# Issue depth of the row gathers in the layer 0 and layer 3 edge phases

A Trainium2 kernel in raw Bass, reviewed for correctness before it was run.

## The reference

~~~python
import numpy as np
import jax
import jax.numpy as jnp
def _softmax(x, axis=-1):
    return jax.nn.softmax(x, axis=axis)
def _gelu(x):
    return jax.nn.gelu(x, approximate=True)
def _silu(x):
    return jax.nn.silu(x)
def _sigmoid(x):
    return jax.nn.sigmoid(x)
def _layernorm(x, axis=-1, eps=1e-05):
    m = jnp.mean(x, axis=axis, keepdims=True)
    v = jnp.var(x, axis=axis, keepdims=True)
    return (x - m) / jnp.sqrt(v + eps)
def _scatter_add(tgt, idx, src, axis=0):
    return tgt.at[idx].add(src)
def _segment_sum(src, seg, n):
    return jax.ops.segment_sum(src, seg, n)
kernel_name = 'mk_gnn_preln_d4_gnn_r8_056812'
def setup_inputs(seed: int=0):
    np.random.seed(seed)
    _w = jnp.asarray
    def _rec_inputs():
        import jax
        import jax.numpy as jnp
        _gk = jax.random.key(seed)
        x = -0.000202 + 1 * jax.random.normal(jax.random.fold_in(_gk, 1), (6250, 128), jnp.float32)
        src = jax.random.randint(jax.random.fold_in(_gk, 2), (100000,), 0, 6250, jnp.int32)
        dst = jnp.minimum((6250 * jax.random.uniform(jax.random.fold_in(_gk, 3), (100000,)) ** 2.0).astype(jnp.int32), 49999)
        _o = jnp.argsort(dst, stable=True)
        src = src[_o]
        dst = dst[_o]
        edge_type_4 = jax.random.randint(jax.random.fold_in(_gk, 13), (100000,), 0, 4, jnp.int32)
        edge_type_64 = jax.random.randint(jax.random.fold_in(_gk, 14), (100000,), 0, 64, jnp.int32)
        edge_weight1 = jax.random.uniform(jax.random.fold_in(_gk, 15), (100000, 1), jnp.float32, 0.0, 1)
        return (x, src, dst, edge_type_4, edge_type_64, edge_weight1)
    x, src, dst, edge_type_4, edge_type_64, edge_weight1 = _rec_inputs()
    def _L0_gnn_setup():
        import jax, jax.numpy as jnp
        import numpy as np
        N, E, H, T = (6250, 75000, 128, 4)
        LN_EPS = 1e-05
        key = jax.random.key(seed)
        ks = jax.random.split(key, 16)
        x = jax.random.normal(ks[0], (N, H), jnp.float32)
        edge_index = jax.random.randint(ks[1], (2, E), 0, N, dtype=jnp.int64)
        edge_type = jax.random.randint(ks[2], (E,), 0, T, dtype=jnp.int64)
        s1 = 1.0 / np.sqrt(2 * H).astype(np.float32)
        s2 = 1.0 / np.sqrt(H).astype(np.float32)
        W1 = jax.random.uniform(ks[3], (T, 2 * H, H), jnp.float32, -s1, s1)
        b1 = jax.random.uniform(ks[4], (T, H), jnp.float32, -s1, s1)
        W2 = jax.random.uniform(ks[5], (T, H, H), jnp.float32, -s2, s2)
        b2 = jax.random.uniform(ks[6], (T, H), jnp.float32, -s2, s2)
        attn_w = jax.random.uniform(ks[7], (T, 2 * H), jnp.float32, -s1, s1)
        attn_b = jax.random.uniform(ks[8], (T,), jnp.float32, -s1, s1)
        w_ih = jax.random.uniform(ks[9], (3 * H, H), jnp.float32, -s2, s2)
        w_hh = jax.random.uniform(ks[10], (3 * H, H), jnp.float32, -s2, s2)
        b_ih = jax.random.uniform(ks[11], (3 * H,), jnp.float32, -s2, s2)
        b_hh = jax.random.uniform(ks[12], (3 * H,), jnp.float32, -s2, s2)
        ln_gamma = jnp.ones((H,), jnp.float32)
        ln_beta = jnp.zeros((H,), jnp.float32)
        return dict(x=x, edge_index=edge_index, edge_type=edge_type, W1=W1, b1=b1, W2=W2, b2=b2, attn_w=attn_w, attn_b=attn_b, w_ih=w_ih, w_hh=w_hh, b_ih=b_ih, b_hh=b_hh, ln_gamma=ln_gamma, ln_beta=ln_beta)
    _L0_gnn_all = _L0_gnn_setup()
    _L0_gnn_in = {k: v for k, v in _L0_gnn_all.items() if k in ('W1', 'b1', 'W2', 'b2', 'attn_w', 'attn_b', 'w_ih', 'w_hh', 'b_ih', 'b_hh', 'ln_gamma', 'ln_beta')}
    del _L0_gnn_all
    def _L1_gnn_setup():
        import jax, jax.numpy as jnp
        import numpy as np
        N, D, DEG, DEPTH = (6250, 128, 32, 1)
        ALPHA = 0.5
        key = jax.random.key(seed)
        k1, k2, k3 = jax.random.split(key, 3)
        features = jax.random.normal(k1, (N, D), dtype=jnp.float32)
        rows = jnp.repeat(jnp.arange(N), DEG)
        offsets = jnp.arange(DEG) * (N // DEG)
        cols = (jnp.arange(N)[:, None] * 13 + offsets[None, :]) % N
        cols = jnp.sort(cols, axis=1).reshape(-1)
        adj_nei = jnp.stack([rows, cols], axis=0)
        bound = float(np.sqrt(6.0 / (D + 1)))
        high_atts = jax.random.uniform(k2, (DEPTH, D), minval=-bound, maxval=bound, dtype=jnp.float32)
        diff_atts = jax.random.uniform(k3, (DEPTH, D), minval=-bound, maxval=bound, dtype=jnp.float32)
        return {'features': features, 'adj_nei': adj_nei, 'high_atts': high_atts, 'diff_atts': diff_atts}
    _L1_gnn_all = _L1_gnn_setup()
    _L1_gnn_in = {k: v for k, v in _L1_gnn_all.items() if k in ('high_atts', 'diff_atts')}
    del _L1_gnn_all
    def _L2_gnn_setup():
        import jax, jax.numpy as jnp
        import numpy as np
        N_NODES = 12500
        N_EDGES = 200000
        IN_FEAT = 128
        OUT_FEAT = 128
        NUM_RELS = 64
        NUM_BASES = 8
        key = jax.random.key(seed)
        ks = jax.random.split(key, 8)
        x = jax.random.normal(ks[0], (N_NODES, IN_FEAT), dtype=jnp.float32)
        norm = jax.random.uniform(ks[1], (N_EDGES, 1), dtype=jnp.float32)
        weight = jax.random.normal(ks[2], (NUM_BASES, IN_FEAT, OUT_FEAT), dtype=jnp.float32) * 0.05
        w_comp = jax.random.normal(ks[3], (NUM_RELS, NUM_BASES), dtype=jnp.float32) * 0.3
        h_bias = jnp.zeros((OUT_FEAT,), dtype=jnp.float32)
        loop_weight = jax.random.normal(ks[4], (IN_FEAT, OUT_FEAT), dtype=jnp.float32) * 0.05
        src = jax.random.randint(ks[5], (N_EDGES,), 0, N_NODES, dtype=jnp.int64)
        dst = jax.random.randint(ks[6], (N_EDGES,), 0, N_NODES, dtype=jnp.int64)
        etypes = jax.random.randint(ks[7], (N_EDGES,), 0, NUM_RELS, dtype=jnp.int64)
        return {'x': x, 'norm': norm, 'weight': weight, 'w_comp': w_comp, 'h_bias': h_bias, 'loop_weight': loop_weight, 'src': src, 'dst': dst, 'etypes': etypes}
    _L2_gnn_all = _L2_gnn_setup()
    _L2_gnn_in = {k: v for k, v in _L2_gnn_all.items() if k in ('weight', 'w_comp', 'h_bias', 'loop_weight')}
    del _L2_gnn_all
    def _L3_gnn_setup():
        import jax, jax.numpy as jnp
        import numpy as np
        N = 12500
        E = 200000
        D = 128
        def _gcn_conv(x, W, b, src, dst, norm, num_nodes):
            h = x @ W
            msg = h[src] * norm[:, None]
            out = jax.ops.segment_sum(msg, dst, num_segments=num_nodes)
            return out + b
        key = jax.random.key(seed)
        ks = jax.random.split(key, 8)
        x = jax.random.normal(ks[0], (N, D), dtype=jnp.float32)
        edge_index = jax.random.randint(ks[1], (2, E), 0, N, dtype=jnp.int32)
        s = 1.0 / np.sqrt(D)
        W1 = jax.random.normal(ks[2], (D, D), dtype=jnp.float32) * s
        W2 = jax.random.normal(ks[3], (D, D), dtype=jnp.float32) * s
        W3 = jax.random.normal(ks[4], (D, D), dtype=jnp.float32) * s
        b1 = jnp.zeros((D,), dtype=jnp.float32)
        b2 = jnp.zeros((D,), dtype=jnp.float32)
        b3 = jnp.zeros((D,), dtype=jnp.float32)
        return {'x': x, 'W1': W1, 'b1': b1, 'W2': W2, 'b2': b2, 'W3': W3, 'b3': b3, 'edge_index': edge_index}
    _L3_gnn_all = _L3_gnn_setup()
    _L3_gnn_in = {k: v for k, v in _L3_gnn_all.items() if k in ('W1', 'b1', 'W2', 'b2', 'W3', 'b3')}
    del _L3_gnn_all
    return {'x': x, 'src': src, 'dst': dst, 'edge_type_4': edge_type_4, 'edge_type_64': edge_type_64, 'edge_weight1': edge_weight1, 'L0_gnn_W1': _L0_gnn_in['W1'], 'L0_gnn_b1': _L0_gnn_in['b1'], 'L0_gnn_W2': _L0_gnn_in['W2'], 'L0_gnn_b2': _L0_gnn_in['b2'], 'L0_gnn_attn_w': _L0_gnn_in['attn_w'], 'L0_gnn_attn_b': _L0_gnn_in['attn_b'], 'L0_gnn_w_ih': _L0_gnn_in['w_ih'], 'L0_gnn_w_hh': _L0_gnn_in['w_hh'], 'L0_gnn_b_ih': _L0_gnn_in['b_ih'], 'L0_gnn_b_hh': _L0_gnn_in['b_hh'], 'L0_gnn_ln_gamma': _L0_gnn_in['ln_gamma'], 'L0_gnn_ln_beta': _L0_gnn_in['ln_beta'], 'L1_gnn_high_atts': _L1_gnn_in['high_atts'], 'L1_gnn_diff_atts': _L1_gnn_in['diff_atts'], 'L2_gnn_weight': _L2_gnn_in['weight'], 'L2_gnn_w_comp': _L2_gnn_in['w_comp'], 'L2_gnn_h_bias': _L2_gnn_in['h_bias'], 'L2_gnn_loop_weight': _L2_gnn_in['loop_weight'], 'L3_gnn_W1': _L3_gnn_in['W1'], 'L3_gnn_b1': _L3_gnn_in['b1'], 'L3_gnn_W2': _L3_gnn_in['W2'], 'L3_gnn_b2': _L3_gnn_in['b2'], 'L3_gnn_W3': _L3_gnn_in['W3'], 'L3_gnn_b3': _L3_gnn_in['b3']}
def reference(x, src, dst, edge_type_4, edge_type_64, edge_weight1, L0_gnn_W1, L0_gnn_b1, L0_gnn_W2, L0_gnn_b2, L0_gnn_attn_w, L0_gnn_attn_b, L0_gnn_w_ih, L0_gnn_w_hh, L0_gnn_b_ih, L0_gnn_b_hh, L0_gnn_ln_gamma, L0_gnn_ln_beta, L1_gnn_high_atts, L1_gnn_diff_atts, L2_gnn_weight, L2_gnn_w_comp, L2_gnn_h_bias, L2_gnn_loop_weight, L3_gnn_W1, L3_gnn_b1, L3_gnn_W2, L3_gnn_b2, L3_gnn_W3, L3_gnn_b3):
    import jax
    import jax.numpy as jnp
    def _L0_gnn_ref(x, edge_index, edge_type, W1, b1, W2, b2, attn_w, attn_b, w_ih, w_hh, b_ih, b_hh, ln_gamma, ln_beta):
        import jax, jax.numpy as jnp
        import numpy as np
        N, E, H, T = (6250, 75000, 128, 4)
        LN_EPS = 1e-05
        src, dst = (edge_index[0], edge_index[1])
        msg_in = jnp.concatenate([x[src], x[dst]], axis=1)
        n_types = W1.shape[0]
        msgs = jnp.zeros((msg_in.shape[0], W1.shape[2]), x.dtype)
        for t in range(n_types):
            h = jax.nn.relu(msg_in @ W1[t] + b1[t])
            m = h @ W2[t] + b2[t]
            score = jax.nn.sigmoid(msg_in @ attn_w[t] + attn_b[t])
            m = m * score[:, None]
            msgs = msgs + jnp.where((edge_type == t)[:, None], m, 0.0)
        agg = jnp.zeros_like(x).at[dst].add(msgs)
        Hd = x.shape[1]
        gi = agg @ w_ih.T + b_ih
        gh = x @ w_hh.T + b_hh
        r = jax.nn.sigmoid(gi[:, :Hd] + gh[:, :Hd])
        z = jax.nn.sigmoid(gi[:, Hd:2 * Hd] + gh[:, Hd:2 * Hd])
        n = jnp.tanh(gi[:, 2 * Hd:] + r * gh[:, 2 * Hd:])
        x_new = (1.0 - z) * n + z * x
        x_new = x_new + x
        mu = jnp.mean(x_new, axis=-1, keepdims=True)
        var = jnp.mean(jnp.square(x_new - mu), axis=-1, keepdims=True)
        return (x_new - mu) * jax.lax.rsqrt(var + LN_EPS) * ln_gamma + ln_beta
    def _L1_gnn_ref(features, adj_nei, high_atts, diff_atts):
        import jax, jax.numpy as jnp
        import numpy as np
        N, D, DEG, DEPTH = (6250, 128, 32, 1)
        ALPHA = 0.5
        n = features.shape[0]
        rows = adj_nei[0]
        cols = adj_nei[1]
        x = jnp.tanh(features)
        for l in range(high_atts.shape[0]):
            neighs = x[cols]
            score = neighs @ high_atts[l] - ALPHA * (neighs @ diff_atts[l])
            m = jax.ops.segment_max(score, rows, num_segments=n, indices_are_sorted=True)
            e = jnp.exp(score - m[rows])
            s = jax.ops.segment_sum(e, rows, num_segments=n, indices_are_sorted=True)
            att = e / s[rows]
            out = jax.ops.segment_sum(neighs * att[:, None], rows, num_segments=n, indices_are_sorted=True)
            x = jnp.tanh(out)
        return x
    def _L2_gnn_ref(x, norm, weight, w_comp, h_bias, loop_weight, src, dst, etypes):
        import jax, jax.numpy as jnp
        import numpy as np
        N_NODES = 12500
        N_EDGES = 200000
        IN_FEAT = 128
        OUT_FEAT = 128
        NUM_RELS = 64
        NUM_BASES = 8
        num_nodes = x.shape[0]
        num_bases = weight.shape[0]
        a = w_comp[etypes]
        z = x[src]
        msg = a[:, 0:1] * (z @ weight[0])
        for b in range(1, num_bases):
            msg = msg + a[:, b:b + 1] * (z @ weight[b])
        msg = msg * norm
        agg = jax.ops.segment_sum(msg, dst, num_segments=num_nodes)
        out = agg + h_bias + x @ loop_weight
        return jax.nn.relu(out)
    def _L3_gnn_ref(x, W1, b1, W2, b2, W3, b3, edge_index):
        import jax, jax.numpy as jnp
        import numpy as np
        N = 12500
        E = 200000
        D = 128
        def _gcn_conv(x, W, b, src, dst, norm, num_nodes):
            h = x @ W
            msg = h[src] * norm[:, None]
            out = jax.ops.segment_sum(msg, dst, num_segments=num_nodes)
            return out + b
        num_nodes = x.shape[0]
        loops = jnp.arange(num_nodes, dtype=edge_index.dtype)
        src = jnp.concatenate([edge_index[0], loops])
        dst = jnp.concatenate([edge_index[1], loops])
        deg = jax.ops.segment_sum(jnp.ones_like(dst, dtype=x.dtype), dst, num_segments=num_nodes)
        dis = jnp.where(deg > 0, jax.lax.rsqrt(deg), 0.0)
        norm = dis[src] * dis[dst]
        h = jax.nn.relu(_gcn_conv(x, W1, b1, src, dst, norm, num_nodes))
        h = jax.nn.relu(_gcn_conv(h, W2, b2, src, dst, norm, num_nodes))
        out = _gcn_conv(h, W3, b3, src, dst, norm, num_nodes)
        return out + x
    edge_index = jnp.stack([src, dst])
    h = jnp.maximum(_layernorm(x, axis=-1), 0.0)
    x = x + _L0_gnn_ref(h, edge_index, edge_type_4, L0_gnn_W1, L0_gnn_b1, L0_gnn_W2, L0_gnn_b2, L0_gnn_attn_w, L0_gnn_attn_b, L0_gnn_w_ih, L0_gnn_w_hh, L0_gnn_b_ih, L0_gnn_b_hh, L0_gnn_ln_gamma, L0_gnn_ln_beta)
    h = jnp.maximum(_layernorm(x, axis=-1), 0.0)
    x = x + _L1_gnn_ref(h, edge_index, L1_gnn_high_atts, L1_gnn_diff_atts)
    h = jnp.maximum(_layernorm(x, axis=-1), 0.0)
    x = x + _L2_gnn_ref(h, edge_weight1, L2_gnn_weight, L2_gnn_w_comp, L2_gnn_h_bias, L2_gnn_loop_weight, src, dst, edge_type_64)
    h = jnp.maximum(_layernorm(x, axis=-1), 0.0)
    x = x + _L3_gnn_ref(h, L3_gnn_W1, L3_gnn_b1, L3_gnn_W2, L3_gnn_b2, L3_gnn_W3, L3_gnn_b3, edge_index)
    return x
_drawn_inputs = setup_inputs
def setup_inputs(seed=0):
    import zlib
    import numpy as np
    out = dict(_drawn_inputs(seed))
    spreads = {'L0_gnn_ln_gamma': (1.0, 0.2),
     'L0_gnn_ln_beta': (0.0, 0.1),
     'L2_gnn_h_bias': (0.0, 0.296),
     'L3_gnn_b1': (0.0, 0.469),
     'L3_gnn_b2': (0.0, 0.291),
     'L3_gnn_b3': (0.0, 0.1)}
    factors = {'L0_gnn_b1': 6.501,
     'L0_gnn_attn_w': 4.303,
     'L0_gnn_attn_b': 44.163,
     'L0_gnn_b_ih': 4.19,
     'L0_gnn_b_hh': 7.21,
     'L1_gnn_diff_atts': 5.932}
    for name, (base, spread) in spreads.items():
        noise = np.random.default_rng([zlib.crc32(name.encode()), seed]).standard_normal(out[name].shape)
        drawn = base * np.exp(spread * noise) if base else spread * noise
        out[name] = jnp.asarray(drawn.astype(out[name].dtype))
    for name, factor in factors.items():
        out[name] = (out[name] * factor).astype(out[name].dtype)
    return out
~~~

## The kernel before

This version passed the check below.

Parts that the change does not touch are left out, as marked.

~~~python
import numpy as np
import concourse.bass as bass
from concourse import mybir
from contextlib import ExitStack
F32 = mybir.dt.float32
BF16 = mybir.dt.bfloat16
I32 = mybir.dt.int32
ALU = mybir.AluOpType
ACT = mybir.ActivationFunctionType
AX = mybir.AxisListType.X
ds = bass.ds
P = 128
N, E, H = 6250, 100000, 128
TYPES, RELS, BASES = 4, 64, 8
EPS = 1e-5
ALPHA = 0.5
LOWEST = -1e30
NW = -(-N // P) + 1
NP = NW * P
LASTW, LASTN = N // P, N % P
EC = -(-E // P)
LAST_EC = E - (P - 1) * EC
SPARE = EC - LAST_EC
G, R, R1 = 4, 4, 8
R3 = 8
R0 = 8
STEP = 32
TILES = -(-(-(-E // P) + NW) // STEP) * STEP
GROUPS = TILES // G
TP = TILES + STEP
SLOTS = P * TILES
DT = -(-EC // G) * G
DG = DT // G
SLOTS_D = P * DT
assert EC + NW - 1 <= TILES
BUCKETS = TYPES * NW
REAL = TYPES * (NW - 1)
CHUNK = REAL // 2
VG = -(-(EC + REAL - 1) // G)
VT = VG * G
COLS = 4
BATCH = 4
KG = -(-EC // COLS)
PF, SF = 6, 2
F_SRC, F_SRCT, F_KEYB, F_KEY, F_REL, F_WEIGHT = range(6)
SW = H + 2
HW = H + 4
LAG0 = 3
BATCH_TILES = 16
STEPS = TILES // BATCH_TILES
assert STEPS * BATCH_TILES == TILES and 2 * RELS == P
BY_ROWS = 3
EARLIER = BY_ROWS * (-(-EC // (COLS * BATCH)))
EARLY = EARLIER + 24
BY_TAKEN, BY_STEP, BY_GRU = 3, 4, 12
MANY = 4 * P
CHUNKS = [(w, min(w + 8, NW)) for w in range(0, NW, 8)]
FOURS = [(w, min(w + 4, NW)) for w in range(0, NW, 4)]
QH, QB = KG // 2, 28
QR = 3 * QB
WCOLS = 16
WCHUNKS = -(-EC // WCOLS)
BLOCKS = KG // QB
assert QH * 2 == KG and BLOCKS * QB == KG and QR <= P and QH <= P
FIELD_CHUNKS = 7
FIELD_ROWS = DT // FIELD_CHUNKS
FIELDS = (F_KEY, F_SRCT, F_REL, F_WEIGHT)
HALF = TILES // 2
assert FIELD_ROWS * FIELD_CHUNKS == DT and FIELD_ROWS <= P
REG_DVE, REG_PE, REG_SP = 32, 64, 96
PLACES, NEEDED, FREED = DG + VG, DG + VG + TILES, DG + VG + TILES + GROUPS
def bcast_mid(ap, n):
    return ap.unsqueeze(1).to_broadcast([ap.shape[0], n, ap.shape[1]])
def bcast_last(ap, n):
    return ap.unsqueeze(2).to_broadcast([ap.shape[0], ap.shape[1], n])
class Scope:
    def __init__(self, nc, name):
        self.nc, self.name, self.ctx, self.work, self.sems = nc, name, ExitStack(), ExitStack(), []
    def __enter__(self):
        self.ctx.__enter__()
        return self
    def __exit__(self, *a):
        self.work.close()
        if self.sems and a[0] is None:
            with self.nc.Block() as block:
                @block.sync
                def _(sp):
                    for semaphore in self.sems:
                        sp.sem_clear(semaphore)
        return self.ctx.__exit__(*a)
    def sb(self, name, shape, dt=F32):
        return self.ctx.enter_context(self.nc.sbuf_tensor(f"{self.name}_{name}", shape, dt))
    def ps(self, name, shape, dt=F32):
        return self.ctx.enter_context(self.nc.psum_tensor(f"{self.name}_{name}", shape, dt))
    def sem(self, name):
        self.sems.append(self.ctx.enter_context(self.nc.semaphore(f"{self.name}_{name}")))
        return self.sems[-1]
    def block(self):
        return self.work.enter_context(self.nc.Block())
def chained(engine, semaphore):
    count = [0]
    def link(instruction):
        count[0] += 1
        instruction.then_inc(semaphore, 1)
        engine.wait_ge(semaphore, count[0])
    return link
def wait(engine, semaphore, value):
    if not isinstance(value, int) or value > 0:
        engine.wait_ge(semaphore, value)
def for_windows(engine, body):
    for z in range(2):
        body(z, z, True)
    with engine.Fori(1, NW // 2) as i:
        for z in range(2):
            body(2 * i + z, z, False)
def for_groups(engine, stages, ring=R, groups=GROUPS):
    lags = [lag for lag, _ in stages]
    iters = groups // ring
    def step(k, i, r):
        for lag, stage in stages:
            g = k - lag
            if not isinstance(g, int) or 0 <= g < groups:
                stage(g, (r - lag) % ring, i + (r - lag) // ring)
    for k in range(min(0, *lags, 0), ring):
        step(k, k // ring, k % ring)
    with engine.Fori(1, iters - 1) as i:
        for r in range(ring):
            step(ring * i + r, i, r)
    for k in range(ring * (iters - 1), groups + max(lags)):
        step(k, k // ring, k % ring)
def each_group(stages, groups, ring):
    lags = [lag for lag, _ in stages]
    for k in range(min(lags), groups + max(lags)):
        for lag, stage in stages:
            if 0 <= k - lag < groups:
                stage(k - lag, (k - lag) % ring)
def gather_groups(pool, ring, freed, gathered, parts, groups=GROUPS):
    for g in range(groups):
        slot = g % ring
        wait(pool, freed, g - ring + 1)
        for j in range(G):
            for rows, table, slots, field in parts:
# ... lines 143 to 276 left out
def prologue(nc, A, D, K, region):
    with Scope(nc, "pro") as s:
# ... lines 279 to 341 left out
        D_ = Ranking(s, K, "d", BUCKETS, hot_d, bucket_d, slot_d, [[bank[:, 2 * z + h, :] for h in range(2)] for z in range(2)],
# ... lines 343 to 348 left out
        S_ = Ranking(s, K, "s", NW, hot_s, bucket_s, slot_s, [[bank[:, 4 + z, :]] for z in range(2)],
# ... lines 350 to 362 left out
        COUNTING = -(-KG // 16)
# ... lines 364 to 472 left out
        def _(v):
# ... lines 474 to 585 left out
            v.scalar_tensor_tensor(regs[REG_DVE:REG_DVE + 1, 0:VT], tau[REG_DVE:REG_DVE + 1, :], 256.0, bt[REG_DVE:REG_DVE + 1, :], ALU.mult, ALU.add)
            v.tensor_scalar(by_pe[:, :, 0:G], fours(inti, REG_PE), R0 * G - 1, None, ALU.bitwise_and)
            v.tensor_copy(by_pe[:, :, G:2 * G], fours(bt, REG_PE))
            link(v.tensor_scalar(group[REG_SP:REG_SP + 1, :], fours(inti, REG_SP)[:, :, G - 1], 2, None, ALU.logical_shift_right))
# ... lines 590 to 604 left out
            link(v.tensor_copy(inti[:, 0:TILES], of_pair[:, 0:TILES]))
            v.tensor_scalar(regs[REG_SP:REG_SP + 1, PLACES:PLACES + TILES], inti[REG_SP:REG_SP + 1, 0:TILES], R3 * G - 1, None, ALU.bitwise_and)
            link(v.tensor_scalar(group[REG_SP:REG_SP + 1, 0:GROUPS],
                                 inti[REG_SP:REG_SP + 1, 0:TILES].rearrange("a (g j) -> a g j", j=G)[:, :, G - 1], 2, None, ALU.logical_shift_right))
# ... lines 609 to 692 left out
                for c in range(2):
                    pe.matmul(bank[0:CHUNK, 4, 2 * n + c:2 * n + c + 1], row[0:1, c * CHUNK:(c + 1) * CHUNK], K["ones"][0:1, 0:1], start=True, stop=True)
            pe.matmul(bank[0:NW, 4, 5:6], ntd[0:1, :], K["ones"][0:1, 0:1], start=True, stop=True)
            pe.matmul(bank[0:NW, 4, 4:5], endd[0:1, :], K["ones"][0:1, 0:1], start=True, stop=True).then_inc(q["cols"], 1)
            pe.wait_ge(q["passed"], 1)
            pe.matmul(bank[:, 3, 0:DG], K["ones"][0:NW - 1, :], passed_o, start=True, stop=True)
            for h in range(2):
                pe.matmul(bank[:, 6 + h, 0:TP // 2], K["ones"][0:NW - 1, :], passed_w[0:NW - 1, h * (TP // 2):(h + 1) * (TP // 2)], start=True, stop=True)
                for c in range(2):
                    pe.matmul(bank[:, h, 0:VT // 2], K["ones"][0:CHUNK, :], passed_u[:, c, h * (VT // 2):(h + 1) * (VT // 2)], start=(c == 0), stop=(c == 1))
            for c in range(2):
                m = pe.matmul(bank[:, 2, 0:DG], K["ones"][0:CHUNK, :], passed_t[:, c, :], start=(c == 0), stop=(c == 1))
            m.then_inc(q["table"], 1)
            pe.wait_ge(q["tabled"], 1)
            pe.wait_ge(q["normed"], 1)
            pe.wait_ge(q["w_cleared"], 1)
            pe.wait_ge(q["w_loaded"], 16 * 6 * TYPES)
            def turn(w):
                wait(pe, q["copied"], w - 1)
                pe.transpose(ptr[:, w % 2, 0:P], hid[:, w, :], K["ident"][:, :]).then_inc(q["turned"], 1)
            def products(w):
                z = w % 2
                pe.wait_ge(q["copied"], w + 1)
                wait(pe, q["pa_out"], w)
                for c in range(2):
                    m = pe.matmul(pa[:, c, 0:half], hT[:, z, :], wa[:, 2 * c:2 * c + 2, :].rearrange("p a c -> p (a c)"), start=True, stop=True)
                m.then_inc(q["pa_done"], 1)
                wait(pe, q["pb_out"], w)
                for c in range(2):
                    m = pe.matmul(pb[:, c, 0:half], hT[:, z, :], wb[:, 2 * c:2 * c + 2, :].rearrange("p a c -> p (a c)"), start=True, stop=True)
                m.then_inc(q["pb_done"], 1)
            turn(0)
            for w in range(NW):
                if w + 1 < NW:
                    turn(w + 1)
                if w == COUNTING:
                    S_.totals(pe)
                    pe.wait_ge(S_.firsts, 1)
                    for b in range(BLOCKS):
                        S_.base(pe, b, off)
                    pe.wait_ge(S_.pieced, BLOCKS)
                products(w)
                for k in counted_with(w):
                    S_.count(pe, k)
                for k in ranked_with(w):
                    S_.slots(pe, k)
            pe.wait_ge(q["pa_out"], NW)
            pe.wait_ge(q["pb_out"], NW)
            pe.wait_ge(q["ends"], 2)
            pe.matmul(bank[0:NW, 7, 0:1], end[0:1, :], K["ones"][0:1, 0:1], start=True, stop=True).then_inc(q["cols"], 1)
            pe.wait_ge(q["passed"], 2)
            for h in range(2):
                m = pe.matmul(bank[0:1, 6 + h, 0:TP // 2], K["ones"][0:NW, 0:1], passed_s[:, h * (TP // 2):(h + 1) * (TP // 2)], start=True, stop=True)
            m.then_inc(q["table"], 1)
def load_windows_of(nc, K, side, g, before=0):
    if isinstance(g, int):
        first = max(G * g - before, 0)
        at = slice(first, G * (g + 1))
    else:
        at = ds(g * G - before, G + before)
    _, windows = nc.values_load_multi_w_load_instructions(
        K["tile_win"][0:1, side, at], engines=[mybir.EngineType.DVE], min_val=0, max_val=NW - 1,
        skip_runtime_bounds_check_because="the chip clamps the windows to NW - 1 as it works them out")
    return [windows[0]] * (G + before - len(windows)) + list(windows)
def edges0(nc, A, D, K, region):
    with Scope(nc, "edge0") as s:
        place = K["x"][:, :, :].rearrange("p w h -> p (w h)")
        used = [0]
        def view(n):
            used[0] += n
            return place[:, used[0] - n:used[0]]
        rows = view(R0 * G * SW).rearrange("p (r c) -> p r c", c=SW)
        hotT = view(2 * G * P).rearrange("p (z n) -> p z n", z=2)
        hidden = view(2 * G * SW).rearrange("p (z g c) -> p z g c", z=2, g=G)
        assert used[0] <= NW * H
        hot = s.sb("hot", [P, 4, G, P])
        p_t = s.ps("p_t", [P, 2, 512])
        p_h = s.ps("p_h", [P, 2, 2, 512])
        p_a = s.ps("p_a", [P, 2, 512])
        q = {n: s.sem(n) for n in ("counted", "hot", "turned", "copied", "summed", "scored", "hidden", "product", "added",
                                   "tiles_in", "freed")}
        gathered = [K["pool_sems"].pop() for _ in range(R0)]
        block = s.block()
        slots, regs = K["slots"], K["regs"]
        sums, table = region[:, 0:BUCKETS, :], region[:, 1:BUCKETS + 1, :]
        two = G // 2
        def load_registers(engine, row, first, count, most):
            _, values = nc.values_load_multi_w_load_instructions(
                regs[row:row + 1, first:first + count], engines=[engine], min_val=0, max_val=most,
                skip_runtime_bounds_check_because="the chip bounds the tiles and buckets as it works them out")
            return list(values)
        @block.sync
        def _(sp):
            def tile_in(g, slot, turn):
                sp.wait_ge(gathered[slot], 16 * G * (turn + 1))
                sp.sem_inc(q["tiles_in"], 1)
            def tile_out(g, slot, turn):
                at = slice(g, g + 1) if isinstance(g, int) else ds(g, 1)
                pairs = sp.value_load(regs[REG_SP:REG_SP + 1, at], min_val=1, max_val=VG)
                sp.wait_ge(q["summed"], pairs)
                sp.sem_inc(q["freed"], 1)
            for_groups(sp, [(0, tile_in), (LAG0, tile_out)], R0, DG)
        @block.gpsimd
        def _(pool):
            for g in range(DG):
                wait(pool, q["freed"], g - R0 + 1)
                for j in range(G):
                    pool.indirect_dma_start(out=rows[:, (g % R0) * G + j, :], out_offset=None, in_=D["tab_src"][:, :],
                                            in_offset=bass.IndirectOffsetOnAxis(ap=slots[:, G * g + j, F_SRCT:F_SRCT + 1].bitcast(I32), axis=0)).then_inc(gathered[g % R0], 16)
            scatter_by_source(pool, K, D, EARLIER, EARLY)
        @block.vector
        def _(v):
            v.memset(hidden[:, :, :, H + 1:H + 2], 1.0).then_inc(q["counted"], 1)
            tile_and_bucket = {}
            def hots(g, slot):
                words = tile_and_bucket[g] = load_registers(mybir.EngineType.DVE, REG_DVE, G * g, G, DT * 256 - 1)
                wait(v, q["product"], g - 3)
                for j in range(G):
                    tile = (words[j] >> 8).with_bounds(min_val=0, max_val=DT - 1)
                    o = v.tensor_scalar(hot[:, slot, j, :], K["iota"][:, 0:P], slots[:, ds(tile, 1), F_KEYB],
                                        K["negoff"][:, G * g + j:G * g + j + 1], ALU.subtract, ALU.is_equal)
                o.then_inc(q["hot"], 1)
            def accumulate(g, slot):
                words = tile_and_bucket.pop(g)
                v.wait_ge(q["product"], g + 1)
                for j in range(G):
                    at = flat(sums[:, ds((words[j] & 255).with_bounds(min_val=0, max_val=BUCKETS - 1), 1), :])
                    wait(v, q["added"], G * g + j)
                    v.scalar_tensor_tensor(at, at, K["keep"][:, G * g + j:G * g + j + 1], p_a[:, j // two, (j % two) * SW:(j % two + 1) * SW],
                                           ALU.mult, ALU.add).then_inc(q["added"], 1)
            each_group([(3, accumulate), (-1, hots)], VG, 4)
        @block.tensor
        def _(pe):
            places_and_buckets = {}
            def registers(g, slot):
                places_and_buckets[g] = load_registers(mybir.EngineType.PE, REG_PE, 2 * G * g, 2 * G, BUCKETS - 1)
            def turn_hots(g, slot):
                pe.wait_ge(q["hot"], g + 1)
                wait(pe, q["copied"], g - 1)
                for j in range(G):
                    m = pe.transpose(p_t[:, slot % 2, j * P:(j + 1) * P], hot[:, slot, j, :], K["ident"][:, :])
                m.then_inc(q["turned"], 1)
            def inputs(g, slot):
                values = places_and_buckets.pop(g)
                pe.wait_ge(q["copied"], g + 1)
                wait(pe, q["hidden"], g - 1)
                for j in range(G):
                    place, bucket = values[j].with_bounds(min_val=0, max_val=R0 * G - 1), values[G + j]
                    at = p_h[:, slot % 2, j // two, (j % two) * SW:(j % two) * SW + H + 1]
                    pe.matmul(at, K["ident"][:, :], flat(rows[:, ds(place, 1), 0:H + 1]), start=True, stop=False)
                    m = pe.matmul(at, hotT[:, slot % 2, j * P:(j + 1) * P], flat(table[:, ds(bucket, 1), 0:H + 1]), start=False, stop=True)
                m.then_inc(q["summed"], 1)
            def outputs(g, slot):
                pe.wait_ge(q["hidden"], g + 1)
                wait(pe, q["added"], G * g)
                for j in range(G):
                    m = pe.matmul(p_a[:, j // two, (j % two) * SW:(j % two + 1) * SW], hot[:, slot, j, :], hidden[:, slot % 2, j, :], start=True, stop=True)
                m.then_inc(q["product"], 1)
            pe.wait_ge(q["counted"], 1)
            each_group([(1, registers), (0, turn_hots), (1, inputs), (2, outputs)], VG, 4)
        @block.scalar
        def _(act):
            def copy_hots(g, slot):
                groups = act.value_load(regs[REG_SP:REG_SP + 1, DG + g:DG + g + 1], min_val=1, max_val=DG)
                act.wait_ge(q["turned"], g + 1)
                wait(act, q["summed"], g - 1)
                act.wait_ge(q["tiles_in"], groups)
                act.activation(hotT[:, slot % 2, :], p_t[:, slot % 2, :], ACT.Copy).then_inc(q["copied"], 1)
            def hide(g, slot):
                z = slot % 2
                act.wait_ge(q["summed"], g + 1)
                wait(act, q["product"], g - 1)
                act.activation(hidden[:, z, :, H].rearrange("p (a b) -> p a b", a=2), p_h[:, z, :, :][:, :, H:H + SW + 1:SW],
                               ACT.Sigmoid).then_inc(q["scored"], 1)
                act.wait_ge(q["scored"], g + 1)
                for j in range(G):
                    a = act.activation(hidden[:, z, j, 0:H], p_h[:, z, j // two, (j % two) * SW:(j % two) * SW + H], ACT.Relu,
                                       scale=hidden[:, z, j, H:H + 1])
                a.then_inc(q["hidden"], 1)
            act.wait_ge(q["counted"], 1)
            each_group([(0, copy_hots), (1, hide)], VG, 4)
def middle(nc, A, D, K, region):
    hid, X = K["h"], K["x"]
    flat_region = region[:, :, :].rearrange("p b c -> p (b c)")
    acc = flat_region[:, 0:NW * TYPES * SW].rearrange("p (w t c) -> p w t c", w=NW, t=TYPES)
    with Scope(nc, "mid") as s:
        comp, rest = s.sb("comp", [P, BASES]), s.sb("rest", [P, BASES])
        piece, pieces = s.sb("piece", [P, BASES, 3], BF16), s.sb("pieces", [P, 2, BASES * 3], BF16)
        rel = s.sb("rel", [P, TILES], BF16)
        coef = s.sb("coef", [P, 2, 2, BATCH_TILES // 2, BASES])
        half_of, rel_number = s.sb("half_of", [P, 1]), s.sb("rel_number", [P, 1])
        place = X[:, :, :].rearrange("p w h -> p (w h)")
        used = [0]
        def view(n, z=1, parts=P):
            used[0] += n
            assert used[0] <= NW * H
            at = place[0:parts, used[0] - n:used[0]]
            return at.rearrange("p (z c) -> p z c", z=z) if z > 1 else at
        w2 = view(TYPES * H, TYPES)
        b2 = view(H, parts=TYPES)
        wi, wh = view(3 * H), view(3 * H)
        bi, bh = view(3), view(3)
        sT = view(TYPES * MANY, TYPES)
        hT = view(2 * MANY, 2)
        cT, aT = view(MANY, parts=TYPES), view(MANY)
        r = view(MANY)
        z_, arg, new, out = (s.sb(n, [P, MANY]) for n in ("update", "arg", "new", "out"))
        before_gru = place[:, used[0] - 9 * MANY:used[0]]
        tile_of = before_gru[0:FIELD_ROWS, 0:TILES]
        turned_fields = before_gru[0:FIELD_ROWS, TILES:TILES + 4 * FIELD_CHUNKS * P].rearrange("p (c f n) -> p c f n", c=FIELD_CHUNKS, f=4)
        chosen, ramps = (z_, arg), (new[:, 0:HALF], out[:, 0:HALF])
# ... lines 904 to 931 left out
        LOADS = 1 + 1 + 4
        BATCHES = -(-NW // 4)
# ... lines 934 to 1431 left out
def finish1_tables2(nc, A, D, K, attended, acc):
    X, hid = K["x"], K["h"]
    C = BASES * H
    with Scope(nc, "tab2") as s:
# ... lines 1436 to 1451 left out
        LAST = len(CHUNKS)
# ... lines 1453 to 1538 left out
def edges2(nc, D, K, acc):
    C = BASES * H
    VB = BASES // 2
    LINKS = 1 + G * (VB - 2)
    PARTS = [0, 1, *range(VB, BASES)]
# ... lines 1544 to 1651 left out
def finish2_table3(nc, A, D, K, acc):
    X, hid = K["x"], K["h"]
    with Scope(nc, "fin2") as s:
# ... lines 1655 to 1662 left out
        LAST = len(CHUNKS)
# ... lines 1664 to 1667 left out
        @block.tensor
        def _(pe):
            pe.wait_ge(q["loaded"], 16)
            table_products(pe, q, lambda n, w: hid[:, w, :], hT, wt, p_t, p_y, K["ident"], lambda n: pe.wait_ge(q["normed"], n // 2 + 1))
        @block.scalar
        def _(act):
            square, root = roots_by_chunks(act, q, hid, tmp, st)
            def turned(n):
                act.wait_ge(q["turned"], n + 1)
                wait(act, q["product"], n - 1)
                width = P * (FOURS[n][1] - FOURS[n][0])
                act.activation(hT[:, n % 2, 0:width], p_t[:, n % 2, 0:width], ACT.Copy).then_inc(q["copied"], 1)
            for i in range(LAST + 2):
                if i < LAST:
                    square(i)
                if 0 <= i - 1 < LAST:
                    root(i - 1)
                if i - 2 >= 0:
                    for n in range(2 * (i - 2), min(2 * (i - 1), len(FOURS))):
                        turned(n)
        @block.vector
        def _(v):
            link = chained(v, q["dve"])
            centre, variance, divide = norm_by_chunks(v, link, q, X, hid, tmp, st)
            for i in range(LAST + 3):
                if i < LAST:
                    w0, w1 = CHUNKS[i]
                    link(v.scalar_tensor_tensor(X[:, w0:w1, :], acc[:, w0:w1, :], 0.0, X[:, w0:w1, :], ALU.max, ALU.add))
                    centre(i)
                if 0 <= i - 1 < LAST:
                    variance(i - 1)
                if 0 <= i - 2 < LAST:
                    divide(i - 2)
                if i - 3 >= 0:
                    for n in range(2 * (i - 3), min(2 * (i - 2), len(FOURS))):
                        table_rows(v, q, K, acc, p_y, n)
def finish3_table3(nc, A, D, K, layer, acc):
    with Scope(nc, f"tab3_{layer}") as s:
        wt = s.sb("wt", [P, H])
        bias = s.sb("bias", [P, 1])
        scaled = s.sb("scaled", [P, 2, MANY])
        hT = s.sb("hT", [P, 2, MANY])
        p_t = s.ps("p_t", [P, 2, 512])
        p_y = s.ps("p_y", [P, 2, 512])
        q = {n: s.sem(n) for n in ("loaded", "scaled", "turned", "copied", "product", "out", "stored")}
        block = s.block()
        @block.sync
        def _(sp):
            sp.dma_start(bias[:, :], A[f"L3_gnn_b{layer - 1}"].rearrange("(p a) -> p a", a=1)).then_inc(q["loaded"], 16)
            sp.dma_start(wt[:, :], A[f"L3_gnn_W{layer}"]).then_inc(q["loaded"], 16)
            store_table(sp, q, D[f"tab3_{layer}"].rearrange("(w p) c -> p w c", p=P), acc)
        @block.tensor
        def _(pe):
            pe.wait_ge(q["loaded"], 32)
            table_products(pe, q, lambda n, w: scaled[:, n % 2, (w - FOURS[n][0]) * H:(w - FOURS[n][0] + 1) * H], hT, wt, p_t, p_y, K["ident"],
                           lambda n: pe.wait_ge(q["scaled"], n + 1))
        @block.scalar
        def _(act):
            act.wait_ge(q["loaded"], 32)
            for n, (w0, w1) in enumerate(FOURS):
                act.wait_ge(q["turned"], n + 1)
                wait(act, q["product"], n - 1)
                act.activation(hT[:, n % 2, 0:P * (w1 - w0)], p_t[:, n % 2, 0:P * (w1 - w0)], ACT.Relu, bias=bias[:, 0:1]).then_inc(q["copied"], 1)
        @block.vector
        def _(v):
            def scale(n):
                w0, w1 = FOURS[n]
                wait(v, q["turned"], n - 1)
                v.tensor_tensor(scaled[:, n % 2, 0:H * (w1 - w0)].rearrange("p (w h) -> p w h", h=H), acc[:, w0:w1, :],
                                bcast_last(K["dis"][:, w0:w1], H), ALU.mult).then_inc(q["scaled"], 1)
            for n in range(len(FOURS) + 2):
                if n < len(FOURS):
                    scale(n)
                if n - 2 >= 0:
                    v.wait_ge(q["scaled"], n - 1)
                    table_rows(v, q, K, acc, p_y, n - 2)
def edges3(nc, A, D, K, layer, acc):
    with Scope(nc, f"edge3_{layer}") as s:
        rows = s.sb("rows", [P, R3 * G, H])
        onehot = s.sb("onehot", [P, 2, G, P])
        psum = s.ps("psum", [P, 2, 512])
        numbers = s.ps("numbers", [P, 512])
        bias = s.sb("bias", [P, H]) if layer == 1 else None
        q = {n: s.sem(n) for n in ("bias_in", "numbered", "rows_added", "onehot_done", "product", "added", "tiles_in", "freed", "ready")}
        gathered = [K["pool_sems"].pop() for _ in range(R3)]
        block = s.block()
        slots = K["slots"]
        regs = K["regs"]
        @block.sync
        def _(sp):
            def tile_in(g, slot, turn):
                sp.wait_ge(gathered[slot], 16 * G * (turn + 1))
                sp.sem_inc(q["tiles_in"], 1)
            def tile_out(g, slot, turn):
                at = slice(FREED + g, FREED + g + 1) if isinstance(g, int) else ds(FREED + g, 1)
                pairs = sp.value_load(regs[REG_SP:REG_SP + 1, at], min_val=1, max_val=GROUPS)
                sp.wait_ge(q["product"], pairs)
                sp.sem_inc(q["freed"], 1)
            if layer == 1:
                sp.dma_start(bias[:, :], A["L3_gnn_b3"].rearrange("(a h) -> a h", a=1).to_broadcast([P, H])).then_inc(q["bias_in"], 16)
                sp.wait_ge(q["bias_in"], 16)
            for_groups(sp, [(0, tile_in), (LAG0, tile_out)], R3, DG)
        @block.gpsimd
        def _(pool):
            for g in range(DG):
                wait(pool, q["freed"], g - R3 + 1)
                for j in range(G):
                    pool.indirect_dma_start(out=rows[:, (g % R3) * G + j, :], out_offset=None, in_=D[f"tab3_{layer}"][:, :],
                                            in_offset=bass.IndirectOffsetOnAxis(ap=slots[:, G * g + j, F_SRC:F_SRC + 1].bitcast(I32), axis=0)).then_inc(gathered[g % R3], 16)
        @block.scalar
        def _(act):
            for g in range(GROUPS):
                groups = act.value_load(regs[REG_SP:REG_SP + 1, NEEDED + g:NEEDED + g + 1], min_val=1, max_val=DG)
                act.wait_ge(q["tiles_in"], groups)
                act.sem_inc(q["ready"], 1)
        @block.vector
        def _(v):
            v.tensor_copy(numbers[:, 0:P], K["iota"][:, 0:P]).then_inc(q["numbered"], 1)
            if layer == 1:
                v.wait_ge(q["bias_in"], 16)
                v.tensor_copy(numbers[:, P:P + H], bias[:, :]).then_inc(q["numbered"], 1)
                for w0, w1 in FOURS:
                    o = v.tensor_tensor(K["x"][:, w0:w1, :], K["x"][:, w0:w1, :], K["h"][:, w0:w1, :], ALU.add)
                o.then_inc(q["rows_added"], 1)
                v.wait_ge(q["rows_added"], 1)
                v.wait_ge(q["numbered"], 2)
                v.tensor_tensor(K["x"][:, :, :], K["x"][:, :, :], bcast_mid(numbers[:, P:P + H], NW), ALU.add).then_inc(q["rows_added"], 1)
            v.wait_ge(q["numbered"], 2 if layer == 1 else 1)
            def hots(g, slot, turn):
                wait(v, q["product"], g - 1)
                v.tensor_tensor(onehot[:, slot % 2, :, :], bcast_last(K["pair_key"][:, ds(g * G, G)], P),
                                bcast_mid(numbers[:, 0:P], G), ALU.is_equal).then_inc(q["onehot_done"], 1)
            def accumulate(g, slot, turn):
                w = load_windows_of(nc, K, 0, g)
                v.wait_ge(q["product"], g + 1)
                for j in range(G):
                    at = flat(acc[:, ds(w[j], 1), :])
                    wait(v, q["added"], G * g + j)
                    v.tensor_tensor(at, at, psum[:, slot % 2, j * P:(j + 1) * P], ALU.add).then_inc(q["added"], 1)
            for_groups(v, [(-1, hots), (0, accumulate)], R3)
        @block.tensor
        def _(pe):
            places = {}
            def registers(g, slot):
                _, values = nc.values_load_multi_w_load_instructions(
                    regs[REG_SP:REG_SP + 1, PLACES + G * g:PLACES + G * (g + 1)], engines=[mybir.EngineType.PE], min_val=0, max_val=R3 * G - 1,
                    skip_runtime_bounds_check_because="the chip masks the places as it works them out")
                places[g] = list(values)
            def products(g, slot):
                values = places.pop(g)
                pe.wait_ge(q["onehot_done"], g + 1)
                pe.wait_ge(q["ready"], g + 1)
                wait(pe, q["added"], G * (g - 1))
                for j in range(G):
                    m = pe.matmul(psum[:, slot % 2, j * P:(j + 1) * P], onehot[:, slot % 2, j, :], flat(rows[:, ds(values[j], 1), :]), start=True, stop=True)
                m.then_inc(q["product"], 1)
            each_group([(0, registers), (1, products)], GROUPS, R3)
def finish_last(nc, out, K, acc):
    X = K["x"]
    with Scope(nc, "last") as s:
        q = {n: s.sem(n) for n in ("scaled", "ready", "stored")}
        block = s.block()
        @block.sync
        def _(sp):
            for c, (w0, w1) in enumerate(CHUNKS):
                sp.wait_ge(q["ready"], c + 1)
                if w1 <= LASTW:
                    sp.dma_start(out[w0 * P:w1 * P, :].rearrange("(w p) h -> p w h", p=P), X[:, w0:w1, :]).then_inc(q["stored"], 16)
            sp.dma_start(out[LASTW * P:N, :], X[0:LASTN, LASTW, :]).then_inc(q["stored"], 16)
            sp.wait_ge(q["stored"], 16 * len(CHUNKS))
        @block.vector
        def _(v):
            for c, (w0, w1) in enumerate(CHUNKS):
                v.tensor_tensor(acc[:, w0:w1, :], acc[:, w0:w1, :], bcast_last(K["dis"][:, w0:w1], H), ALU.mult).then_inc(q["scaled"], 1)
            for c, (w0, w1) in enumerate(CHUNKS):
                v.wait_ge(q["scaled"], c + 1)
                v.tensor_tensor(X[:, w0:w1, :], X[:, w0:w1, :], acc[:, w0:w1, :], ALU.add).then_inc(q["ready"], 1)
def build(nc, A, out, stop=99):
    def scratch(name, shape):
        return nc.dram_tensor(name, shape, F32).ap()
    D = {
        "slots_d": scratch("slots_d", [SLOTS_D + TILES - DT + SPARE, PF]), "slots_s": scratch("slots_s", [SLOTS + SPARE, SF]),
        "tile_of": scratch("tile_of", [1, TILES]), "pair_key": scratch("pair_key", [P, TILES]), "pair_src": scratch("pair_src", [P, TILES]),
        "tab_src": scratch("tab_src", [NP * TYPES, SW]),
        "rel_rows": nc.dram_tensor("rel_rows", [TILES, P], BF16).ap(),
        "coef": scratch("coef", [P, TILES * BASES]), "tab1": scratch("tab1", [NP, HW]), "tab2": scratch("tab2", [NP, BASES * H]),
    }
    for layer in (1, 2, 3):
        D[f"tab3_{layer}"] = scratch(f"tab3_{layer}", [NP, H])
    with Scope(nc, "all") as s:
        K = {
            "iota": s.sb("iota", [P, BUCKETS]), "pid": s.sb("pid", [P, 1]), "ones": s.sb("ones", [P, P]), "ident": s.sb("ident", [P, P]),
            "iota_b": s.sb("iota_b", [P, BUCKETS], BF16),
            "ident_b": s.sb("ident_b", [P, P], BF16),
            "regs": s.sb("regs", [P, VG * (2 * G + 1)], I32),
            "dis": s.sb("dis", [P, NW]),
            "pool_sems": [s.ctx.enter_context(nc.semaphore(f"pool_dma{n}")) for n in range(R0 + R + 3 * R3 + R1)],
            "scattered": [s.ctx.enter_context(nc.semaphore(f"scattered{z}")) for z in range(4)],
        }
        K["tile_win"] = K["regs"][0:1, 0:2 * TP].rearrange("a (s t) -> a s t", s=2)
        K["h"], K["x"] = s.sb("h", [P, NW, H]), s.sb("x", [P, NW, H])
        K["slots"] = s.sb("slots", [P, DT, PF])
        with Scope(nc, "acc0") as a:
            K["pays"], K["row_s"] = a.sb("pays", [P, EC, SF]), a.sb("row_s", [P, EC], I32)
            region = a.sb("acc", [P, BUCKETS + 1, SW])
            with Scope(nc, "pair") as b:
                K["negoff"], K["keep"] = b.sb("negoff", [P, VT]), b.sb("keep", [P, VT])
                prologue(nc, A, D, K, region)
                edges0(nc, A, D, K, region)
            middle(nc, A, D, K, region)
        with Scope(nc, "acc2") as a:
# ... lines 1879 to 1891 left out
INPUTS = ["x", "src", "dst", "edge_type_4", "edge_type_64", "edge_weight1"] + \
# ... lines 1893 to 1895 left out
def kernel(**inputs):
# ... lines 1897 to 1903 left out
    A = {n: nc.dram_tensor(f"in_{n}", a.shape, mybir.dt.from_np(a.dtype), kind="ExternalInput").ap() for n, a in laid.items()}
    out = nc.dram_tensor("out", (N, H), F32, kind="ExternalOutput").ap()
# ... lines 1906 to 1909 left out
~~~

## The change

The change separates how far the Pool queue runs ahead from how many row buffers exist. The rings keep their eight groups (`R0`, `R3`), but a new constant `LEAD = 3` limits the gathers to a few groups beyond what the consumers have released. Fewer indirect DMAs are then outstanding at once, while SBUF layout, ring slots and register tables stay as they were. The same limit is applied in `edges0` and in all three calls of `edges3`.

~~~diff
--- before.py
+++ after.py
@@ -22,8 +22,9 @@
 LAST_EC = E - (P - 1) * EC
 SPARE = EC - LAST_EC
 G, R, R1 = 4, 4, 8
 R3 = 8
+LEAD = 3
 R0 = 8
 STEP = 32
 TILES = -(-(-(-E // P) + NW) // STEP) * STEP
 GROUPS = TILES // G
@@ -794,9 +795,9 @@
             for_groups(sp, [(0, tile_in), (LAG0, tile_out)], R0, DG)
         @block.gpsimd
         def _(pool):
             for g in range(DG):
-                wait(pool, q["freed"], g - R0 + 1)
+                wait(pool, q["freed"], g - LEAD + 1)
                 for j in range(G):
                     pool.indirect_dma_start(out=rows[:, (g % R0) * G + j, :], out_offset=None, in_=D["tab_src"][:, :],
                                             in_offset=bass.IndirectOffsetOnAxis(ap=slots[:, G * g + j, F_SRCT:F_SRCT + 1].bitcast(I32), axis=0)).then_inc(gathered[g % R0], 16)
             scatter_by_source(pool, K, D, EARLIER, EARLY)
@@ -1769,9 +1770,9 @@
             for_groups(sp, [(0, tile_in), (LAG0, tile_out)], R3, DG)
         @block.gpsimd
         def _(pool):
             for g in range(DG):
-                wait(pool, q["freed"], g - R3 + 1)
+                wait(pool, q["freed"], g - LEAD + 1)
                 for j in range(G):
                     pool.indirect_dma_start(out=rows[:, (g % R3) * G + j, :], out_offset=None, in_=D[f"tab3_{layer}"][:, :],
                                             in_offset=bass.IndirectOffsetOnAxis(ap=slots[:, G * g + j, F_SRC:F_SRC + 1].bitcast(I32), axis=0)).then_inc(gathered[g % R3], 16)
         @block.scalar
~~~

## The check

The check is the build for the chip, then a run in the instruction-level simulator with its race detector on. The run must end, and the outputs must be finite and agree with the reference within bounds. The ways it can end:

A. it passes
B. a data race: two accesses to the same memory (SBUF, PSUM or DRAM) that nothing orders, a PSUM bank conflict among them
C. a semaphore race: a wait that different increments can meet, or an increment or clear that is not ordered with a wait and can change what the wait sees
D. deadlock or hang: instructions wait on each other for ever, whether the build finds the cycle, the simulator stops, or the run times out
E. NaN or inf turns up in an output or on the way
F. wrong values: finite, but they differ from the reference by more than the check allows
G. a read of memory that was never written or still holds another tile's data, or an access out of bounds
H. the build refuses the kernel: no space, an operand or instruction that the hardware rules do not allow, or a check of the builder such as low-precision accumulation
I. the chip stops the program with an error

## The review, before the run

The edit touches only the wait value before each group of gathers on Pool, so the main risk is progress. Memory ordering can only become stricter.

**Release chain in `edges0` (riskiest).** Two semaphores form a loop between Pool and SP.
- Pool issues group g after `wait(pool, q["freed"], g - LEAD + 1)`, that is `freed >= g - 2`.
- Its four gathers raise `gathered[g % R0]` by 16 each, 64 in all.
- SP runs `for_groups(sp, [(0, tile_in), (LAG0, tile_out)], R0, DG)` with `LAG0 = 3`. At step k it runs `tile_in(k)` first and `tile_out(k - 3)` second, because `step` walks the stages in list order.
- `tile_in` blocks on `sp.wait_ge(gathered[slot], 16 * G * (turn + 1))`.
- `tile_out` performs the only `sp.sem_inc(q["freed"], 1)`.

Trip by trip:
- Pool: g = 0, 1, 2 give wait values -2, -1 and 0, which `wait` skips, so these groups are issued. At g = 3 the value is 1, so Pool blocks until `freed >= 1`.
- SP: steps 0, 1 and 2 run only `tile_in`, since k - 3 is negative. `tiles_in` reaches 3 and `freed` stays 0.
- SP step 3: `tile_in(3)` has slot 3 and turn 0, so it waits for `gathered[3] >= 64`. Only Pool's gathers of group 3 and of later groups raise that semaphore. `tile_out(0)`, which would make `freed` 1, comes after this wait in SP's stream.

Pool waits for `freed` from SP, and SP waits for `gathered[3]` from Pool. Nothing else increments either one: `freed` belongs to this scope, and each `gathered` semaphore is popped from `pool_sems` for this phase alone.

In general, `freed = g - 2` needs `tile_out(g - 3)`, which runs in step g behind `tile_in(g)`. The gather lead must exceed `LAG0`. A lead of 4 would wait for `tile_out(g - 4)`, which runs in step g - 1. The earlier depth of 8 first waited at g = 8 for `tile_out(0)`, which completes in step 3.

**Can the consumers break the cycle?** ACT's `copy_hots` waits on `tiles_in`, which stops at 3. PE and DVE can finish pairs of groups 0 to 2. Raising `summed` does not help, because SP has not reached the `wait_ge(q["summed"], pairs)` in `tile_out(0)`. Everything needing group 3 stalls, and `scatter_by_source` is never reached.

**`edges3`.** It has the same stage list, the same `LAG0` and the same Pool wait, so the same cycle would occur in each layer. `edges0` comes first.

**Row buffers.** Slot g % 8 is rewritten eight groups later. `freed >= g - 2` implies that group g - 8 was released, so no overwrite race is added.

**Gather counts.** Each group contributes 4 × 16 = 64 per slot and turn, matching the wait. The Trainium skill's "DMA: Bandwidth & Descriptors" says that only the full 16 shows a DMA has landed, and the wait uses full multiples. Reuse of a slot still follows `tile_in` of its earlier turn.

**Loop totals.** EC = 782, DT = 784 and DG = 196. `for_groups` unrolls steps 0 to 7, loops 8 to 183 and unrolls 184 to 198. That gives 196 `tile_in` and 196 `tile_out` calls, so the totals match. The fault is order, not count.

**Register tables.** Places are masked with `R0 * G - 1` and `R3 * G - 1`, and the ring index still uses `R0` and `R3`, so tables and slots agree.

**Shapes, PSUM, dtypes and numerics.** No instruction or operand changes, so the build rules and PSUM use stay as in the passing version.

The place that deserves the least trust is the pairing of `g - LEAD + 1` with `LAG0 = 3` in SP's loop.

Chances: A 2%, B 1%, C 1%, D 94%, E 0%, F 1%, G 0%, H 1%, I 0%.

Forecast: D.

## The result

The version deadlocked.

~~~text
DeadlockException: Deadlock detected!
simulate(): machine quiescent with 6 timeline(s) still parked — deadlock:
  core 0 I-15711: parked on SemWait { wait: SyncWait { sync_type: semaphore, id: 140, ant_name: Some("pool_dma40"), wait_mode: sem_ge_imm, wait_value: Some(64), wait_reg: None }, receive_overhead_ns: 0 }
  core 0 I-16169: parked on SemWait { wait: SyncWait { sync_type: semaphore, id: 219, ant_name: Some("edge0_freed"), wait_mode: sem_ge_imm, wait_value: Some(1), wait_reg: None }, receive_overhead_ns: 8 }
  core 0 I-19153: parked on SemWait { wait: SyncWait { sync_type: semaphore, id: 216, ant_name: Some("edge0_product"), wait_mode: sem_ge_imm, wait_value: Some(3), wait_reg: None }, receive_overhead_ns: 11 }
  core 0 I-42328: parked on SemWait { wait: SyncWait { sync_type: semaphore, id: 212, ant_name: Some("edge0_copied"), wait_mode: sem_ge_imm, wait_value: Some(4), wait_reg: None }, receive_overhead_ns: 12 }
  core 0 I-65360: parked on SemWait { wait: SyncWait { sync_type: semaphore, id: 218, ant_name: Some("edge0_tiles_in"), wait_mode: sem_ge_reg, wait_value: None, wait_reg: Some("Activation_tmp_load_all_regs_65348") }, receive_overhead_ns: 8 }
  core 0 I-65362: parked on DeviceAcquire { device: Engine { engine: Activation, component: WAIT_STAGE }, role: OTHER, parts: DeviceParts { mask: 65535, mode: 0 } }
  Core 0: SP waits for PL, PL waits for SP.
  The program has branches, so an instruction said to be still to come may never run.
  Core 0: SP is stuck at I-15711 (EventSemaphore, just before kernel.py:792): pool_dma40 (Sem140) is 0 and must be >= 64. PL I-16170 (DMACopy, kernel.py:801) would add 16, but comes 1 instruction after I-16169, where PL is stuck; 99 more instructions would add to it.
  Core 0: PL is stuck at I-16169 (RegisterMove, just before kernel.py:801): edge0_freed (Sem219) is 0 and must be >= 1. SP I-15722 (EventSemaphore, just before kernel.py:792) would add 1, but comes 4 instructions after I-15711, where SP is stuck; 27 more instructions would add to it.
  Core 0: PE is stuck at I-42328 (EventSemaphore, just before kernel.py:843): edge0_copied (Sem212) is 3 and must be >= 4. ACT I-65360 (Activation, kernel.py:861) would add 1, but ACT is stuck at it; 241 more instructions would add to it.
  Core 0: DVE is stuck at I-19153 (EventSemaphore, just before kernel.py:822): edge0_product (Sem216) is 2 and must be >= 3. PE I-42398 (Matmult, kernel.py:850) would add 1, but comes 21 instructions after I-42328, where PE is stuck; 242 more instructions would add to it.
[cut]
~~~

## The repair

A later version passed the same check. Against the failing version:

~~~diff
--- before.py
+++ after.py
@@ -17,19 +17,19 @@
 LOWEST = -1e30
 NW = -(-N // P) + 1
 NP = NW * P
 LASTW, LASTN = N // P, N % P
 EC = -(-E // P)
 LAST_EC = E - (P - 1) * EC
 SPARE = EC - LAST_EC
 G, R, R1 = 4, 4, 8
 R3 = 8
-LEAD = 3
+LEAD = 4
 R0 = 8
 STEP = 32
 TILES = -(-(-(-E // P) + NW) // STEP) * STEP
 GROUPS = TILES // G
 TP = TILES + STEP
 SLOTS = P * TILES
 DT = -(-EC // G) * G
 DG = DT // G
 SLOTS_D = P * DT
@@ -40,19 +40,19 @@
 VG = -(-(EC + REAL - 1) // G)
 VT = VG * G
 COLS = 4
 BATCH = 4
 KG = -(-EC // COLS)
 PF, SF = 6, 2
 F_SRC, F_SRCT, F_KEYB, F_KEY, F_REL, F_WEIGHT = range(6)
 SW = H + 2
 HW = H + 4
-LAG0 = 3
+LAG0 = 1
 BATCH_TILES = 16
 STEPS = TILES // BATCH_TILES
 assert STEPS * BATCH_TILES == TILES and 2 * RELS == P
 BY_ROWS = 3
 EARLIER = BY_ROWS * (-(-EC // (COLS * BATCH)))
 EARLY = EARLIER + 24
 BY_TAKEN, BY_STEP, BY_GRU = 3, 4, 12
 MANY = 4 * P
 CHUNKS = [(w, min(w + 8, NW)) for w in range(0, NW, 8)]
~~~

## Which parts matter

Each of these was run through the same check:

- only the part of the repair at lines 26 to 26 (from `LEAD = 3`) of the failing version: passed the check
- only the part of the repair at lines 49 to 49 (from `LAG0 = 3`) of the failing version: passed the check

## Why

The fault is the pairing of two constants. `LEAD = 3` sets Pool's wait, `wait(pool, q["freed"], g - LEAD + 1)`. `LAG0 = 3` sets SP's order, `for_groups(sp, [(0, tile_in), (LAG0, tile_out)], R0, DG)`. The change added the first and left the second alone.

**SP's stream.** In step k, `tile_in(k)` comes first and `tile_out(k - 3)` second. Steps 0 to 2 contain only `tile_in`. In step 3, the wait of `tile_in(3)`, `sp.wait_ge(gathered[slot], 16 * G * (turn + 1))` with slot 3 and turn 0, stands before `tile_out(0)`. The first `sp.sem_inc(q["freed"], 1)` of the phase is in `tile_out(0)`.

**Pool's stream.** For g = 0, 1, 2 the value `g - LEAD + 1` is -2, -1 and 0, and `wait` skips it. For g = 3 it is 1, and that wait stands before the four gathers of group 3.

So SP, at the wait, needs `gathered[3]` to reach 64, which only Pool's later gathers raise. Pool, at its wait, needs `freed` to reach 1, which only SP's later increment raises.

The report says the same: `pool_dma40 (Sem140) is 0 and must be >= 64`, and `edge0_freed (Sem219) is 0 and must be >= 1`. There are 8 + 4 + 24 + 8 = 44 pool semaphores, popped from the end. `gathered[3]` is therefore `pool_dma40`, provided that no earlier phase pops any.

The other engines are victims:
- ACT is parked on `edge0_tiles_in`. Three copies are done, so it is in `copy_hots(3)`; SP has counted in three groups.
- PE waits for `copied` 4, which is `inputs(3)`. In step 4 that comes before `outputs(2)`, so `product` stays at 2.
- DVE waits for `product` 3, which comes first in `accumulate(2)`.

**The repair.** Its two lines are `LEAD = 4` and `LAG0 = 1`. Each was run alone and each passed, so either one is enough.
- With `LEAD = 4` and `LAG0 = 3`, group g needs `freed >= g - 3`. That is satisfied by `tile_out(g - 4)` in SP's step g - 1, behind `tile_in(g - 1)`, which Pool has already issued.
- With `LEAD = 3` and `LAG0 = 1`, group g needs `tile_out(g - 3)`. It runs in step g - 2, behind `tile_in(g - 2)`, also already issued.

Both cure the fault, because each breaks the circular order itself: the lead becomes larger than the lag. Neither hides the cycle from the simulator. The two together only widen the margin `LEAD - LAG0` to 3; it is 1 with `LEAD = 4` alone and 2 with `LAG0 = 1` alone. No line of the repair is unrelated to the fault.

**Not settled.** `edges3` has the same stage list and the same wait, so the same cycle is expected there. The failing run stopped in `edges0`, so that was not run; the partial repairs did pass through all phases. `tile_out` also waits for `summed` or `product`, at counts worked out from the edge data. No run shows whether the margin holds for other inputs.

## On a chip

The same hang should occur on the chip: SP and Pool each take their own stream in order, and neither semaphore has another source in the code shown. The Trainium skill's page "Debugging Trainium Hangs" lists unsatisfiable semaphore waits as a cause of hangs that end in an execution timeout. No chip run is shown.

## The review in hindsight

The review named the fault and the letter. The deciding step was to write SP's stage order beside Pool's wait for the first groups: "`tile_out(0)`, which would make `freed` 1, comes after this wait in SP's stream." The report confirms both ends, with `freed` at 0 against 1 and the pool semaphore at 0 against 64. Its rule that "The gather lead must exceed `LAG0`" and its remark on a lead of 4 agree with the run in which only `LEAD = 4` was changed, which passed.

One detail is too generous: "PE and DVE can finish pairs of groups 0 to 2." The report has `edge0_product` at 2. PE is stuck in `inputs(3)`, which stands before `outputs(2)` in step 4, so pair group 2 is copied but never multiplied out. Following the stage order of PE's `each_group`, as was done for SP, would have shown it. The conclusion did not rest on this.

## What to carry to other kernels

When a producer's run-ahead is reduced, compare it with the lag at which the consumer's stream releases slots, as well as with the number of buffers. If the release of group g - lag sits behind the arrival wait of group g in one in-order stream, the producer must be able to issue more than lag groups before its first wait on a release. Write out the first few trips of both streams in code order: matching totals of waits and increments do not rule out a cycle.
